# A change to a kernel

A Trainium2 kernel in raw Bass for eight cores. Each change is traced through the code before it is run; then its result is given, and at the end why.

## The inputs

From the reference program:

~~~python
kernel_name = 'mk_adj_resnorm_d1_adj_r2_6a1ece'
_drawn_inputs = setup_inputs
def setup_inputs(seed: int=0):
    np.random.seed(seed)
    _w = jnp.asarray
    def _rec_inputs():
        import jax
        import jax.numpy as jnp
        _gk = jax.random.key(seed)
        x = -9.806e-05 + 1 * jax.random.normal(jax.random.fold_in(_gk, 1), (8192, 128), jnp.float32)
        _a = jax.random.bernoulli(jax.random.fold_in(_gk, 2), 0.00195312, (8192, 8192))
        _a = jnp.logical_or(_a, jnp.eye(8192, dtype=bool))
        _af = _a.astype(jnp.float32)
        adj = _af
        return (x, adj)
    x, adj = _rec_inputs()
    def _L0_gnn_setup():
        import jax, jax.numpy as jnp
        import numpy as np
        N, F_IN, HEADS, F_OUT = (2048, 128, 4, 32)
        DENSITY = 0.05
        key = jax.random.key(seed)
        k_x, k_adj, k_w, k_as, k_ad, k_b = jax.random.split(key, 6)
        x = jax.random.normal(k_x, (N, F_IN), dtype=jnp.float32)
        adj = (jax.random.uniform(k_adj, (N, N)) < DENSITY).astype(jnp.float32)
        adj = jnp.maximum(adj, jnp.eye(N, dtype=jnp.float32))
        weight = jax.random.normal(k_w, (HEADS * F_OUT, F_IN), dtype=jnp.float32) * 0.1
        att_src = jax.random.normal(k_as, (1, HEADS, F_OUT), dtype=jnp.float32) * 0.1
        att_dst = jax.random.normal(k_ad, (1, HEADS, F_OUT), dtype=jnp.float32) * 0.1
        bias = jax.random.normal(k_b, (HEADS * F_OUT,), dtype=jnp.float32) * 0.1
        return {'x': x, 'adj_matrix': adj, 'weight': weight, 'att_src': att_src, 'att_dst': att_dst, 'bias': bias}
    _L0_gnn_all = _L0_gnn_setup()
    _L0_gnn_in = {k: v for k, v in _L0_gnn_all.items() if k in ('weight', 'att_src', 'att_dst', 'bias')}
    del _L0_gnn_all
    return {'x': x, 'adj': adj, 'L0_gnn_weight': _L0_gnn_in['weight'], 'L0_gnn_att_src': _L0_gnn_in['att_src'], 'L0_gnn_att_dst': _L0_gnn_in['att_dst'], 'L0_gnn_bias': _L0_gnn_in['bias']}
def setup_inputs(seed=0):
    import zlib
    import numpy as np
    out = dict(_drawn_inputs(seed))
    spreads = {}
    factors = {}
    for name, (base, spread) in spreads.items():
        noise = np.random.default_rng([zlib.crc32(name.encode()), seed]).standard_normal(out[name].shape)
        drawn = base * np.exp(spread * noise) if base else spread * noise
        out[name] = jnp.asarray(drawn.astype(out[name].dtype))
    for name, factor in factors.items():
        out[name] = (out[name] * factor).astype(out[name].dtype)
    return out
~~~

## The kernel

This version passes the check below.

~~~python
import numpy as np
import concourse.bass as bass
from concourse import mybir
from contextlib import ExitStack
F32 = mybir.dt.float32
F16 = mybir.dt.float16
F8 = mybir.dt.float8e4
I32 = mybir.dt.int32
ALU = mybir.AluOpType
ACT = mybir.ActivationFunctionType
AX = mybir.AxisListType
CORES = 8
P = 128
UT = 2
def gat_residual_layernorm(nc, xT, x_own, adj, weights, att_cols, bias, out):
    FEAT, N = xT.shape
    OWN = x_own.shape[0]
    HEADS = 4
    PASSES = 2
    HP = HEADS // PASSES
    FO = FEAT // HEADS
    TILES = N // P
    BLKS = OWN // P
    UNITS = TILES // UT
    TOTAL = PASSES * UNITS
    VW = FO + 1
    PW = 2 * VW
    HALF = HP * PW
    RW = HP * VW
    SETS = HP + 1
    ROW = HEADS * VW
    BANK = 512
    MAXIMA = HEADS + 2
    HBANK = 4
    HBANKS = 4
    NMASK = 9
    EDGE = [1, 3]
    CH = 4
    CHUNKS = TILES // CH
    PART_TILES = [4, 4] + [8] * (TILES // 8 - 1) + [8] * (TILES // 8) * (PASSES - 1)
    PARTS = len(PART_TILES)
    PART_START = [sum(PART_TILES[:n]) for n in range(PARTS + 1)]
    PART_UNIT = [t // UT for t in PART_START]
    PART_OF = [max(n for n in range(PARTS) if PART_UNIT[n] <= k) for k in range(PASSES * (TILES // UT))]
    WIDE = max(PART_TILES)
    FIRST = PART_TILES[0]
    QC = FIRST * HP
    QU = UT * HP
    NF = 2
    NV = 3
    CAST_FROM = 10
    XLOADS = [512, 512, 1024, 1024, 1024, 1024, 1024, 1024, 512, 512]
    X_AHEAD = 3
    S_EARLY = 14
    DCOLS = ROW + HEADS
    SIGN_SHIFT = 3
    FLAG = 2.0 ** -5
    TOP = 2.0 ** 15
    EPS = 1e-5
    PAIRS = [(j, h) for h in range(HP) for j in range(UT)]
    DBC_AFTER = [1, 2]
    PIECE = BANK
    NEGATED_EARLY = 2
    EARLY_COMPARES = ((4, 0, 0), (5, 0, 1), (6, 1, 0), (7, 1, 1), (8, 2, 0), (9, 2, 1), (10, 3, 0), (11, 3, 1))
    EARLY_SIGNS = ((9, 0), (13, 0), (17, 1), (21, 1), (25, 2), (29, 2))
    FIRST_PACK = 13
    EARLY_UNITS = 4
    LEAD = 2
    ADJ_FIRST = 2
    X_BEFORE_ADJ = 6
    RES_BEHIND = 4
    ADJ_HALF = UNITS // 2
    WEIGHTS_AT = 10
    BIAS_AT = 26
    SUMS_AT = 1
    EARLY_SIGNED = 3
    FIRST_ENDS = 8
    ENDS_AT = 4
    WARM = 28
    WA_WARM = 8
    KEEP_WARM = 12
    GROUPS = [(0, 2), (2, 3), (5, 3)]
    SCALAR_NORMS = 2
    def vector_pairs(k):
        if k < UNITS:
            return PAIRS[:1] if k > 4 and k % 2 else PAIRS[:2]
        if k < UNITS + 5 or k >= TOTAL - 3:
            return PAIRS[:2]
        return PAIRS[:1] if k < UNITS + 14 or k % 2 else PAIRS[:2]
    def scalar_pairs(k):
        return [p for p in PAIRS if p not in vector_pairs(k)]
    ctx = ExitStack()
    with ctx:
        def sb(name, shape, dt):
            return ctx.enter_context(nc.sbuf_tensor(name, shape, dt))
        def sem(name):
            return ctx.enter_context(nc.semaphore(name))
        x_all = sb("x_all", [P, N], F32)
        adj_low = sb("adj_low", [P, ADJ_HALF, UT, OWN], F8)
        adj_high = x_all[:, :].bitcast(F8).rearrange("p (u j m) -> p u j m", u=UNITS - ADJ_HALF, j=UT)
        def adj_unit(u):
            return adj_low[:, u, :, :] if u < ADJ_HALF else adj_high[:, u - ADJ_HALF, :, :]
        mask8 = sb("mask8", [P, NMASK, HP, UT, OWN], F8)
        mask_words = (mask8[:, :, :, :, :].rearrange("p q h j m -> p (q h j m)").bitcast(I32)
                      .rearrange("p (q h w) -> p q h w", q=NMASK, h=HP))
        d_bc = sb("d_bc", [P, HEADS, OWN], F32)
        hp = sb("hp", [P, PASSES, TILES * RW], F32)
        hq = hp[:, :, :].rearrange("p s (q v) -> p (s q) v", v=VW)
        raw = hp[:, 0, 0:BLKS * SETS * 2 * PW].rearrange("p (b k c) -> p b k c", b=BLKS, k=SETS)
        fbuf = sb("fbuf", [P, NF, WIDE * HP, 2, VW], F32)
        vals = sb("vals", [P, NV, 2, WIDE, HALF], F16)
        x_res = sb("x_res", [P, BLKS, FEAT], F32)
        y = sb("y", [P, BLKS, FEAT], F32)
        nmean = sb("nmean", [P, BLKS], F32)
        rden = sb("rden", [P, BLKS, HP], F32)
        stats = sb("stats", [P, BLKS, PASSES, 6], F32)
        mv = sb("mv", [P, BLKS, 2], F32)
        rstd = sb("rstd", [P, BLKS], F32)
        halfpow = sb("halfpow", [P, BLKS], F32)
        bias_bc = sb("bias_bc", [P, FEAT], F32)
        SC = PASSES * TILES * HP
        s_all = sb("s_all", [P, SC], F32)
        neg_s = sb("neg_s", [P, SC], F32)
        s_shift = sb("s_shift", [P, SC], F32)
        e12 = sb("e12", [P, SC, 2], F32)
        d_col = sb("d_col", [P, HEADS, BLKS], F32)
        w_m = sb("w_m", [P, HEADS, BLKS], F32)
        x_top = sb("x_top", [P, len(XLOADS) + 1], F32)
        w_sum = sb("w_sum", [P, 1], F32)
        s_part = sb("s_part", [P, HEADS, 2], F32)
        mx = sb("mx", [P, MAXIMA], F32)
        mx_top = sb("mx_top", [MAXIMA, 1], F32)
        mx_diag = sb("mx_diag", [MAXIMA, MAXIMA], F32)
        mxa = sb("mxa", [P, MAXIMA], F32)
        bound = sb("bound", [P, 1], F32)
        hscale = sb("hscale", [P, 1], F32)
        mx_scale = sb("mx_scale", [MAXIMA, MAXIMA], F32)
        ident = sb("ident", [P, P], F32)
        ones = sb("ones", [MAXIMA, P], F32)
        zeros16 = sb("zeros16", [P, P], F16)
        warm = sb("warm", [P, 2], F32)
        w_in = sb("w_in", [P, 2, FEAT], F32)
        w_rhs = sb("w_rhs", [P, DCOLS], F32)
        w_heads = w_rhs[:, 0:ROW].rearrange("p (h v) -> p h v", h=HEADS)
        head_of = sb("head_of", [P, HEADS], F32)
        att_in = sb("att_in", [P, 2], F32)
        att = sb("att", [P, 2 * HEADS], F32)
        ps = ctx.enter_context(nc.psum_tensor("ps", [P, 8, BANK], F32))
        w_loaded = sem("w_loaded")
        att_loaded = sem("att_loaded")
        bias_loaded = sem("bias_loaded")
        res_loaded = sem("res_loaded")
        x_loaded = [sem(f"x_loaded{i}") for i in range(len(XLOADS))]
        a_loaded = [sem(f"a_loaded{i}") for i in range(UNITS)]
        out_stored = sem("out_stored")
        pool_const = sem("pool_const")
        consts_ready = sem("consts_ready")
        scale_ready = sem("scale_ready")
        half_ready = sem("half_ready")
        att_ready = sem("att_ready")
        wa_ready = sem("wa_ready")
        wa_copied = sem("wa_copied")
        dcol_copied = sem("dcol_copied")
        dbc_ready = sem("dbc_ready")
        dbc_scalar = sem("dbc_scalar")
        dbc_vector = sem("dbc_vector")
        h_ready = sem("h_ready")
        h_copied = sem("h_copied")
        s_copied = sem("s_copied")
        negated = sem("negated")
        reduced = sem("reduced")
        mx_ready = sem("mx_ready")
        mxT_ready = sem("mxT_ready")
        diag_ready = sem("diag_ready")
        mxa_ready = sem("mxa_ready")
        shifted = sem("shifted")
        ones_set = sem("ones_set")
        exps_ready = sem("exps_ready")
        exps_scaled = sem("exps_scaled")
        weights_ready = sem("weights_ready")
        weights_shifted = sem("weights_shifted")
        dve_step = sem("dve_step")
        first_f = sem("first_f")
        first_hi = sem("first_hi")
        first_lo = sem("first_lo")
        f_ready = sem("f_ready")
        hi_ready = sem("hi_ready")
        hi_cast = sem("hi_cast")
        lo_ready = sem("lo_ready")
        compared = sem("compared")
        signs_ready = sem("signs_ready")
        masks_ready = sem("masks_ready")
        units_done = sem("units_done")
        sums_done = sem("sums_done")
        sums_out = sem("sums_out")
        low_out = sem("low_out")
        first_end = sem("first_end")
        res_biased = sem("res_biased")
        zeros_ready = sem("zeros_ready")
        final_step = sem("final_step")
        var_ready = sem("var_ready")
        rstd_ready = sem("rstd_ready")
        nmean_ready = sem("nmean_ready")
        y_scaled = sem("y_scaled")
        y_ready = sem("y_ready")
        starts = [sum(XLOADS[:i]) for i in range(len(XLOADS) + 1)]
        LAST = slice((PASSES - 1) * HP * FO, FEAT)
        def block_sums(b):
            return ps[:, b, 0:SETS * 2 * PW].rearrange("p (k c) -> p k c", k=SETS)
        def totals(own):
            return raw[:, own, HP, 0:RW].rearrange("p b (h v) -> p b h v", h=HP)
        def masked(own, k):
            return raw[:, own, 0:HP, k * VW:(k + 1) * VW]
        def weights_of(own, i):
            return (w_m[:, i * HP:(i + 1) * HP, own].rearrange("p h b -> p b h").unsqueeze(3)
                    .to_broadcast([P, own.stop - own.start, HP, VW]))
        def factors(n, t0, t1):
            return fbuf[:, n % NF, t0 * HP:t1 * HP, :, :].rearrange("p (t h) k v -> p t (h k v)", t=t1 - t0)
        block = ctx.enter_context(nc.Block())
        @block.sync
        def _(sp):
            sp.dma_start(att_in[:, :], att_cols).then_inc(att_loaded, 16)
            for i in range(len(XLOADS)):
                sp.dma_start(x_all[:, starts[i]:starts[i + 1]], xT[:, starts[i]:starts[i + 1]]).then_inc(x_loaded[i], 16)
            sp.dma_start(bias_bc[:, :], bias.partition_broadcast(P)).then_inc(bias_loaded, 16)
            sp.wait_ge(a_loaded[RES_BEHIND], 16)
            sp.dma_start(x_res[:, :, :], x_own.rearrange("(b p) f -> p b f", p=P)).then_inc(res_loaded, 16)
            out_t = out.rearrange("(b p) f -> p b f", p=P)
            scaled = 0
            for e, (b0, nb) in enumerate(GROUPS):
                if e < SCALAR_NORMS:
                    scaled += nb
                    sp.wait_ge(y_scaled, scaled)
                else:
                    sp.wait_ge(y_ready, e - SCALAR_NORMS + 1)
                sp.dma_start(out_t[:, b0:b0 + nb, :], y[:, b0:b0 + nb, :]).then_inc(out_stored, 16)
            sp.wait_ge(out_stored, 16 * len(GROUPS))
        @block.tensor
        def _(pe):
            def zero_products(n, bank):
                for _ in range(n):
                    nc.tensor.matmul(ps[:, bank, 0:P], zeros16[:, :], zeros16[:, :], start=True, stop=True)
            pe.wait_ge(zeros_ready, 1)
            zero_products(WARM, 1)
            pe.wait_ge(w_loaded, 16)
            pe.wait_ge(att_ready, 1)
            nc.tensor.matmul(ps[:, 0, 0:2 * HEADS], w_in[:, 0, :], att[:, :], start=True, stop=True).then_inc(wa_ready, 1)
            zero_products(WA_WARM, 1)
            pe.wait_ge(wa_copied, 1)
            def spread_target(i, bank):
                h, half = divmod(i, 2)
                nc.tensor.matmul(ps[:, bank, :], w_rhs[:, ROW + h:ROW + h + 1].to_broadcast([P, P]),
                                 x_all[:, half * PIECE:(half + 1) * PIECE], start=True, stop=True).then_inc(dbc_ready, 1)
            loads = 0
            for c in range(CHUNKS):
                while starts[loads] < (c + 1) * CH * P:
                    pe.wait_ge(x_loaded[loads], 16)
                    loads += 1
                if c >= HBANKS // 2:
                    pe.wait_ge(h_copied, 2 * (c - HBANKS // 2 + 1))
                cols = DCOLS if c * CH < BLKS else ROW
                for j in range(CH):
                    t = c * CH + j
                    last = nc.tensor.matmul(ps[:, HBANK + (2 * c + j // 2) % HBANKS, j % 2 * DCOLS:j % 2 * DCOLS + cols],
                                            x_all[:, t * P:(t + 1) * P], w_rhs[:, 0:cols], start=True, stop=True)
                    if j % 2:
                        last.then_inc(h_ready, 1)
                if c in DBC_AFTER:
                    h = DBC_AFTER.index(c)
                    spread_target(2 * h, 2 - 2 * h)
                    spread_target(2 * h + 1, 3 - 2 * h)
            pe.wait_ge(dbc_scalar, 2)
            pe.wait_ge(dbc_vector, 2)
            spread_target(4, 2)
            pe.wait_ge(mx_ready, 1)
            nc.tensor.transpose(ps[0:MAXIMA, 0, 0:P], mx[:, :], ident[:, :]).then_inc(mxT_ready, 1)
            spread_target(5, 3)
            pe.wait_ge(diag_ready, 1)
            nc.tensor.matmul(ps[:, 1, 0:MAXIMA], ones[:, :], mx_diag[:, :], start=True, stop=True).then_inc(mxa_ready, 1)
            pe.wait_ge(h_copied, 2 * CHUNKS)
            spread_target(6, 6)
            spread_target(7, 7)
            zero_products(KEEP_WARM, 0)
            def open_block(i, b):
                if i:
                    pe.wait_ge(sums_out, b + 1)
                elif b == 2:
                    pe.wait_ge(dbc_scalar, 4)
                elif b == 6:
                    pe.wait_ge(dbc_vector, 3)
                elif b == 7:
                    pe.wait_ge(dbc_scalar, 5)
                nc.tensor.matmul(ps[:, b, 0:1], zeros16[:, :], zeros16[:, 0:1], start=True, stop=False, skip_group_check=True)
            def close_block(b):
                nc.tensor.matmul(ps[:, b, 0:1], zeros16[:, :], zeros16[:, 0:1],
                                 start=False, stop=True, skip_group_check=True).then_inc(sums_done, 1)
            def await_unit(k):
                if k < PART_UNIT[1]:
                    pe.wait_ge(first_lo, k + 1)
                elif k in PART_UNIT:
                    pe.wait_ge(lo_ready, PART_OF[k])
                pe.wait_ge(masks_ready, k + 1)
            def products(k, b):
                u = k % UNITS
                m = slice(b * P, (b + 1) * P)
                n = PART_OF[k]
                for j in range(UT):
                    v = vals[:, n % NV, :, (k - PART_UNIT[n]) * UT + j, :]
                    nc.tensor.matmul(ps[:, b, HP * 2 * PW:SETS * 2 * PW].rearrange("p (l h v) -> p l h v", l=2, h=HP),
                                     adj_unit(u)[:, j, m], v.rearrange("p l (h w) -> p l h w", h=HP)[:, :, :, 0:VW],
                                     start=False, stop=False, skip_group_check=True)
                    for h in range(HP):
                        last = nc.tensor.matmul(ps[:, b, h * 2 * PW:(h + 1) * 2 * PW].rearrange("p (l w) -> p l w", l=2),
                                                mask8[:, k % NMASK, h, j, m], v[:, :, h * PW:(h + 1) * PW],
                                                start=False, stop=False, skip_group_check=True)
                return last
            for i in range(PASSES):
                for u in range(UNITS - EDGE[i]):
                    k = i * UNITS + u
                    await_unit(k)
                    for b in range(BLKS):
                        if u == 0:
                            open_block(i, b)
                        last = products(k, b)
                    last.then_inc(units_done, 1)
                for b in range(BLKS):
                    for u in range(UNITS - EDGE[i], UNITS):
                        k = i * UNITS + u
                        if b == 0:
                            await_unit(k)
                        last = products(k, b)
                        if b == BLKS - 1:
                            last.then_inc(units_done, 1)
                    close_block(b)
        @block.scalar
        def _(act):
            act.dma_start(w_in[:, :, :], weights).then_inc(w_loaded, 16)
            act.wait_ge(consts_ready, 1)
            nc.scalar.activation(warm[:, 1:2], ident[:, 0:1], ACT.Exp)
            def sign(k, j, h):
                i, u = divmod(k, UNITS)
                at = (i * TILES + u * UT + j) * HP + h
                return nc.scalar.activation(mask8[:, k % NMASK, h, j, :], d_bc[:, i * HP + h, :],
                                            ACT.Sign, bias=s_all[:, at:at + 1], saturate=False)
            def copy_target(i, bank):
                h, half = divmod(i, 2)
                act.wait_ge(dbc_ready, i + 1)
                nc.scalar.copy(d_bc[:, h, half * PIECE:(half + 1) * PIECE], ps[:, bank, :]).then_inc(dbc_scalar, 1)
            turn = 0
            for n in range(2 * CHUNKS):
                act.wait_ge(h_ready, n + 1)
                tiles = ps[:, HBANK + n % HBANKS, 0:2 * DCOLS].rearrange("p (t w) -> p t w", t=2)
                if 2 * n < BLKS:
                    nc.scalar.copy(d_col[:, :, 2 * n:2 * n + 2].rearrange("p h t -> p t h"), tiles[:, :, ROW:DCOLS]).then_inc(dcol_copied, 1)
                nc.scalar.copy(hp[:, :, 2 * n * RW:(2 * n + 2) * RW].rearrange("p s (t w) -> p t s w", t=2),
                               tiles[:, :, 0:ROW].rearrange("p t (s w) -> p t s w", s=PASSES)).then_inc(h_copied, 1)
                if n % 2 and n // 2 in DBC_AFTER:
                    copy_target(2 * DBC_AFTER.index(n // 2), 2 - 2 * DBC_AFTER.index(n // 2))
                for at, k in EARLY_SIGNS:
                    if at == n:
                        j, h = scalar_pairs(k)[turn % 2]
                        act.wait_ge(s_copied, 2)
                        act.wait_ge(dbc_vector, h + 1)
                        act.wait_ge(dbc_scalar, h + 1)
                        last = sign(k, j, h)
                        if turn % 2:
                            last.then_inc(signs_ready, 1)
                        turn += 1
            copy_target(4, 2)
            copy_target(5, 3)
            act.wait_ge(shifted, 1)
            nc.scalar.activation(e12[:, 0:QC, 0], s_shift[:, 0:QC], ACT.Exp).then_inc(exps_ready, 1)
            nc.scalar.activation(e12[:, 0:QC, 1], s_shift[:, 0:QC], ACT.Exp, scale=0.2).then_inc(exps_ready, 1)
            def high_parts(n):
                if n >= NV:
                    act.wait_ge(units_done, PART_UNIT[n - NV + 1])
                act.wait_ge(f_ready, n)
                tiles = PART_TILES[n]
                nc.scalar.copy(vals[:, n % NV, 0, 0:tiles, :], factors(n, 0, tiles)).then_inc(hi_ready, 1)
            def signs(k):
                if k >= NMASK:
                    act.wait_ge(units_done, k - NMASK + 1)
                for j, h in scalar_pairs(k):
                    last = sign(k, j, h)
                last.then_inc(signs_ready, 1)
            def evacuate(b):
                act.wait_ge(sums_done, b + 1)
                nc.scalar.copy(raw[:, b, :, :], block_sums(b)).then_inc(sums_out, 1)
            for u in range(FIRST // UT):
                act.wait_ge(first_f, u + 1)
                nc.scalar.copy(vals[:, 0, 0, u * UT:(u + 1) * UT, :], factors(0, u * UT, (u + 1) * UT)).then_inc(first_hi, 1)
            copy_target(7, 7)
            act.wait_ge(shifted, 2)
            nc.scalar.activation(e12[:, QC:SC, 0], s_shift[:, QC:SC], ACT.Exp).then_inc(exps_ready, 1)
            nc.scalar.activation(e12[:, QC:SC, 1], s_shift[:, QC:SC], ACT.Exp, scale=0.2).then_inc(exps_ready, 1)
            high_parts(1)
            for k in range(EARLY_SIGNED, TOTAL):
                if k == UNITS:
                    act.wait_ge(dbc_vector, 3)
                signs(k)
                if k == EARLY_SIGNED:
                    high_parts(2)
                elif k + 3 in PART_UNIT[3:CAST_FROM]:
                    high_parts(PART_OF[k + 3])
                if k == WEIGHTS_AT + 1:
                    act.wait_ge(weights_shifted, 1)
                    nc.scalar.activation(w_m[:, :, :], w_m[:, :, :], ACT.Exp, scale=0.8).then_inc(weights_ready, 1)
                if k == UNITS + SUMS_AT:
                    for b in range(BLKS):
                        evacuate(b)
            def scale_group(e):
                b0, nb = GROUPS[e]
                act.wait_ge(nmean_ready, e + 1)
                for o in range(b0, b0 + nb):
                    nc.scalar.activation(y[:, o, :], y[:, o, :], ACT.Identity, bias=nmean[:, o:o + 1],
                                         scale=rstd[:, o:o + 1]).then_inc(y_scaled, 1)
            act.wait_ge(first_end, FIRST_ENDS)
            for b0, nb in GROUPS:
                for b in range(b0, b0 + nb):
                    act.wait_ge(sums_done, BLKS + b + 1)
                    nc.scalar.copy(raw[:, b, :, PW:2 * PW], block_sums(b)[:, :, PW:2 * PW]).then_inc(low_out, 1)
            for e in range(SCALAR_NORMS):
                scale_group(e)
        @block.vector
        def _(dve):
            steps = [0]
            def link(ins):
                steps[0] += 1
                ins.then_inc(dve_step, 1)
                dve.wait_ge(dve_step, steps[0])
            nc.vector.memset(zeros16[:, :], 0.0).then_inc(zeros_ready, 1)
            nc.vector.memset(ones[:, :], 1.0)
            nc.vector.memset(x_top[:, len(XLOADS):len(XLOADS) + 1], 1.0)
            dve.wait_ge(consts_ready, 1)
            dve.wait_ge(att_loaded, 16)
            for k in range(2):
                last = nc.vector.tensor_scalar(att[:, k * HEADS:(k + 1) * HEADS], head_of[:, :], att_in[:, k:k + 1], None, ALU.mult)
            last.then_inc(att_ready, 1)
            dve.wait_ge(w_loaded, 16)
            nc.vector.tensor_copy(w_heads[:, :, 0:FO], w_in[:, 1, :].rearrange("f (h v) -> f h v", h=HEADS))
            dve.wait_ge(wa_ready, 1)
            nc.vector.tensor_copy(w_heads[:, :, FO], ps[:, 0, 0:HEADS])
            nc.vector.tensor_copy(w_rhs[:, ROW:DCOLS], ps[:, 0, HEADS:2 * HEADS]).then_inc(wa_copied, 1)
            link(nc.vector.tensor_reduce(w_sum[:, :], w_in[:, 0, :], axis=AX.X, op=ALU.add, apply_absolute_value=True))
            nc.vector.tensor_scalar(mx[:, HEADS + 1:MAXIMA], w_sum[:, :], 1.0, None, ALU.max)
            s_tiles = s_all[:, :].rearrange("p (s t h) -> p s t h", s=PASSES, h=HP)
            s_in_hp = hq[:, :, FO].rearrange("p (s t h) -> p s t h", s=PASSES, h=HP)
            def largest_s(t0, t1, to):
                return nc.vector.tensor_reduce(s_part[:, :, to].rearrange("p (s h) -> p s h", s=PASSES),
                                               s_in_hp[:, :, t0:t1, :].rearrange("p s t h -> p s h t"), axis=AX.X, op=ALU.max)
            def compare(k, pairs):
                i, u = divmod(k, UNITS)
                for j, h in pairs:
                    at = (i * TILES + u * UT + j) * HP + h
                    last = nc.vector.tensor_scalar(mask8[:, k % NMASK, h, j, :], d_bc[:, i * HP + h, :],
                                                   neg_s[:, at:at + 1], 0.5, ALU.is_gt, ALU.subtract, saturate=False)
                return last
            def pack_unit(k):
                if k < UNITS:
                    dve.wait_ge(a_loaded[k], 16)
                dve.wait_ge(compared, k + 1)
                dve.wait_ge(signs_ready, k + 1)
                flags = mask_words[:, k % NMASK, :, :]
                adj_words = adj_unit(k % UNITS).rearrange("p j m -> p (j m)").bitcast(I32)
                nc.vector.scalar_tensor_tensor(flags, flags, SIGN_SHIFT,
                                               adj_words.unsqueeze(1).to_broadcast([P, HP, UT * OWN // 4]),
                                               ALU.logical_shift_right, ALU.bitwise_and).then_inc(masks_ready, 1)
            def negate_s(t0, t1, i):
                at = slice((i * TILES + t0) * HP, (i * TILES + t1) * HP)
                return nc.vector.tensor_scalar(neg_s[:, at], s_all[:, at], -1.0, None, ALU.mult)
            loads = 0
            for c in range(CHUNKS):
                while loads < len(XLOADS) and starts[loads] < min((c + X_AHEAD) * CH * P, N):
                    dve.wait_ge(x_loaded[loads], 16)
                    nc.vector.tensor_reduce(x_top[:, loads:loads + 1], x_all[:, starts[loads]:starts[loads + 1]], axis=AX.X,
                                            op=ALU.max, apply_absolute_value=True).then_inc(reduced, 1)
                    loads += 1
                dve.wait_ge(h_copied, 2 * (c + 1))
                if c == CHUNKS - 1:
                    largest_s(S_EARLY * CH, TILES, 1).then_inc(reduced, 1)
                nc.vector.tensor_copy(s_tiles[:, :, c * CH:(c + 1) * CH, :], s_in_hp[:, :, c * CH:(c + 1) * CH, :]).then_inc(s_copied, 1)
                if c in DBC_AFTER:
                    h = DBC_AFTER.index(c)
                    dve.wait_ge(dbc_ready, 2 * h + 2)
                    nc.vector.tensor_copy(d_bc[:, h, PIECE:OWN], ps[:, 3 - 2 * h, :]).then_inc(dbc_vector, 1)
                if c == S_EARLY - 1:
                    largest_s(0, S_EARLY * CH, 0).then_inc(reduced, 1)
                if c == NEGATED_EARLY:
                    dve.wait_ge(s_copied, EARLY_UNITS * UT // CH)
                    negate_s(0, EARLY_UNITS * UT, 0).then_inc(negated, 1)
                for at, k, pair in EARLY_COMPARES:
                    if at == c:
                        dve.wait_ge(negated, 1)
                        j, h = vector_pairs(k)[pair]
                        dve.wait_ge(dbc_scalar, h + 1)
                        dve.wait_ge(dbc_vector, h + 1)
                        last = compare(k, [(j, h)])
                        if pair == len(vector_pairs(k)) - 1:
                            last.then_inc(compared, 1)
                if c == FIRST_PACK:
                    pack_unit(0)
                if c == CHUNKS - 2:
                    dve.wait_ge(reduced, len(XLOADS) + 1)
                    nc.vector.tensor_reduce(mx[:, HEADS:HEADS + 1], x_top[:, :], axis=AX.X, op=ALU.max)
            dve.wait_ge(reduced, len(XLOADS) + 2)
            nc.vector.tensor_reduce(mx[:, 0:HEADS], s_part[:, :, :], axis=AX.X, op=ALU.max).then_inc(mx_ready, 1)
            dve.wait_ge(s_copied, CHUNKS)
            negate_s(EARLY_UNITS * UT, TILES, 0)
            negate_s(0, TILES, 1).then_inc(negated, 1)
            dve.wait_ge(mxT_ready, 1)
            dve.wait_ge(scale_ready, 1)
            link(nc.vector.tensor_reduce(mx_top[:, :], ps[0:MAXIMA, 0, 0:P], axis=AX.X, op=ALU.max))
            nc.vector.tensor_scalar(mx_diag[:, :], mx_scale[:, :], mx_top[:, :], None, ALU.mult).then_inc(diag_ready, 1)
            dve.wait_ge(mxa_ready, 1)
            def shift(maxima, t0, t1, passes):
                return nc.vector.tensor_tensor(
                    s_shift[:, :].rearrange("p (s t h) -> p s t h", s=PASSES, h=HP)[:, passes, t0:t1, :], s_tiles[:, passes, t0:t1, :],
                    maxima.rearrange("p (s h) -> p s h", s=PASSES)[:, passes, :].unsqueeze(2)
                    .to_broadcast([P, passes.stop - passes.start, t1 - t0, HP]), ALU.subtract)
            shift(ps[:, 1, 0:HEADS], 0, CH, slice(0, 1)).then_inc(shifted, 1)
            link(nc.vector.tensor_copy(mxa[:, :], ps[:, 1, 0:MAXIMA]))
            link(nc.vector.tensor_tensor(bound[:, :], mxa[:, HEADS:HEADS + 1], mxa[:, HEADS + 1:MAXIMA], ALU.mult))
            link(nc.vector.reciprocal(hscale[:, :], bound[:, :]))
            dve.wait_ge(ones_set, 1)
            dve.wait_ge(exps_ready, 2)
            for u in range(FIRST // UT):
                pairs = slice(u * QU, (u + 1) * QU)
                for k in range(2):
                    last = nc.vector.scalar_tensor_tensor(fbuf[:, 0, pairs, k, :], hq[:, pairs, :], hscale[:, :],
                                                          e12[:, pairs, k].unsqueeze(2).to_broadcast([P, QU, VW]), ALU.mult, ALU.mult)
                last.then_inc(first_f, 1)
            def first_low_parts(u):
                tiles = slice(u * UT, (u + 1) * UT)
                dve.wait_ge(first_hi, u + 1)
                nc.vector.tensor_tensor(vals[:, 0, 1, tiles, :], factors(0, u * UT, (u + 1) * UT),
                                        vals[:, 0, 0, tiles, :], ALU.subtract).then_inc(first_lo, 1)
            first_low_parts(0)
            shift(mxa[:, 0:HEADS], CH, TILES, slice(0, 1))
            shift(mxa[:, 0:HEADS], 0, TILES, slice(1, PASSES)).then_inc(shifted, 1)
            first_low_parts(1)
            dve.wait_ge(dbc_ready, 7)
            nc.vector.tensor_copy(d_bc[:, 3, 0:PIECE], ps[:, 6, :]).then_inc(dbc_vector, 1)
            def low_parts(n):
                if n < CAST_FROM:
                    dve.wait_ge(hi_ready, n)
                else:
                    dve.wait_ge(hi_cast, 16 * (n - CAST_FROM + 1))
                tiles = PART_TILES[n]
                nc.vector.tensor_tensor(vals[:, n % NV, 1, 0:tiles, :], factors(n, 0, tiles),
                                        vals[:, n % NV, 0, 0:tiles, :], ALU.subtract).then_inc(lo_ready, 1)
            def product(n):
                if n == NF:
                    dve.wait_ge(first_lo, FIRST // UT)
                elif n > NF:
                    dve.wait_ge(lo_ready, n - NF)
                q = slice(PART_START[n] * HP, PART_START[n + 1] * HP)
                shape = [P, q.stop - q.start, 2, VW]
                nc.vector.tensor_tensor(fbuf[:, n % NF, 0:shape[1], :, :], hq[:, q, :].unsqueeze(2).to_broadcast(shape),
                                        e12[:, q, :].unsqueeze(3).to_broadcast(shape), ALU.mult).then_inc(f_ready, 1)
            def compare_unit(k):
                if k >= TOTAL:
                    return
                if k >= NMASK:
                    dve.wait_ge(units_done, k - NMASK + 1)
                if k == UNITS:
                    dve.wait_ge(dbc_scalar, 5)
                    dve.wait_ge(dbc_vector, 3)
                compare(k, vector_pairs(k)).then_inc(compared, 1)
            everything = slice(0, BLKS)
            first = y[:, :, 0:HP * FO].rearrange("p b (h v) -> p b h v", h=HP)
            def end_first_pass(at):
                total = totals(everything)
                if at == 0:
                    dve.wait_ge(sums_out, BLKS)
                    last = nc.vector.tensor_tensor(raw[:, :, :, 0:PW], raw[:, :, :, 0:PW], raw[:, :, :, PW:2 * PW], ALU.add)
                elif at == 1:
                    dve.wait_ge(first_end, 1)
                    for h in range(HP):
                        last = nc.vector.scalar_tensor_tensor(total[:, :, h, :], total[:, :, h, :], FLAG, masked(everything, 0)[:, :, h, :],
                                                              ALU.mult, ALU.subtract)
                elif at == 2:
                    dve.wait_ge(weights_ready, 1)
                    dve.wait_ge(first_end, 2)
                    last = nc.vector.tensor_tensor(total, total, weights_of(everything, 0), ALU.mult)
                elif at == 3:
                    dve.wait_ge(first_end, 3)
                    last = nc.vector.tensor_tensor(total, total, masked(everything, 1), ALU.add)
                elif at == 4:
                    dve.wait_ge(first_end, 4)
                    last = nc.vector.reciprocal(rden[:, :, :], total[:, :, :, FO])
                elif at == 5:
                    dve.wait_ge(first_end, 5)
                    last = nc.vector.tensor_tensor(first, total[:, :, :, 0:FO], rden[:, :, :].unsqueeze(3).to_broadcast([P, BLKS, HP, FO]), ALU.mult)
                elif at == 6:
                    dve.wait_ge(res_biased, 1)
                    dve.wait_ge(first_end, 6)
                    last = nc.vector.tensor_tensor(y[:, :, 0:HP * FO], y[:, :, 0:HP * FO], x_res[:, :, 0:HP * FO], ALU.add)
                else:
                    dve.wait_ge(first_end, 7)
                    for b in range(BLKS):
                        last = nc.vector.bn_stats(stats[:, b, 0, :], y[:, b, 0:HP * FO])
                last.then_inc(first_end, 1)
            dve.wait_ge(exps_ready, 4)
            nc.vector.tensor_scalar(e12[:, QC:SC, :], e12[:, QC:SC, :], hscale[:, :], None, ALU.mult).then_inc(exps_scaled, 1)
            dve.wait_ge(exps_scaled, 1)
            product(1)
            dve.wait_ge(negated, 2)
            pack_unit(1)
            low_parts(1)
            product(2)
            for k in range(2, TOTAL):
                compare_unit(k + LEAD)
                if k == WEIGHTS_AT:
                    dve.wait_ge(dcol_copied, BLKS // 2)
                    nc.vector.tensor_tensor(w_m[:, :, :], d_col[:, :, :], mxa[:, 0:HEADS].unsqueeze(2).to_broadcast([P, HEADS, BLKS]),
                                            ALU.add).then_inc(weights_shifted, 1)
                if k == BIAS_AT:
                    dve.wait_ge(bias_loaded, 16)
                    dve.wait_ge(res_loaded, 16)
                    nc.vector.tensor_tensor(x_res[:, :, :], x_res[:, :, :], bias_bc[:, :].unsqueeze(1).to_broadcast([P, BLKS, FEAT]),
                                            ALU.add).then_inc(res_biased, 1)
                if k + 1 in PART_UNIT[2:PARTS]:
                    n = PART_OF[k + 1]
                    low_parts(n)
                    if n + 1 < PARTS:
                        product(n + 1)
                pack_unit(k)
                if 0 <= k - UNITS - ENDS_AT < FIRST_ENDS:
                    end_first_pass(k - UNITS - ENDS_AT)
            done = [0]
            done_of = [0] * len(GROUPS)
            def step(e, ins):
                done[0] += 1
                done_of[e] = done[0]
                ins.then_inc(final_step, 1)
            def after_step(e):
                dve.wait_ge(final_step, done_of[e])
            def own_of(e):
                b0, nb = GROUPS[e]
                return slice(b0, b0 + nb)
            def add_parts(e):
                own = own_of(e)
                dve.wait_ge(low_out, own.stop)
                sums = ps[:, own, 0:SETS * 2 * PW].rearrange("p b (k c) -> p b k c", k=SETS)
                step(e, nc.vector.tensor_tensor(raw[:, own, :, 0:PW], sums[:, :, :, 0:PW], raw[:, own, :, PW:2 * PW], ALU.add))
            def subtract_masked(e):
                own = own_of(e)
                after_step(e)
                for h in range(HP):
                    last = nc.vector.scalar_tensor_tensor(totals(own)[:, :, h, :], totals(own)[:, :, h, :], FLAG,
                                                          masked(own, 0)[:, :, h, :], ALU.mult, ALU.subtract)
                step(e, last)
            def weigh(e):
                own = own_of(e)
                after_step(e)
                step(e, nc.vector.tensor_tensor(totals(own), totals(own), weights_of(own, PASSES - 1), ALU.mult))
            def add_masked(e):
                own = own_of(e)
                after_step(e)
                step(e, nc.vector.tensor_tensor(totals(own), totals(own), masked(own, 1), ALU.add))
            def invert(e):
                own = own_of(e)
                after_step(e)
                step(e, nc.vector.reciprocal(rden[:, own, :], totals(own)[:, :, :, FO]))
            def divide(e):
                own = own_of(e)
                after_step(e)
                step(e, nc.vector.tensor_tensor(y[:, own, LAST].rearrange("p b (h v) -> p b h v", h=HP), totals(own)[:, :, :, 0:FO],
                                                rden[:, own, :].unsqueeze(3).to_broadcast([P, own.stop - own.start, HP, FO]), ALU.mult))
            def residual(e):
                own = own_of(e)
                after_step(e)
                step(e, nc.vector.tensor_tensor(y[:, own, LAST], y[:, own, LAST], x_res[:, own, LAST], ALU.add))
            def moments(e):
                own = own_of(e)
                after_step(e)
                for b in range(own.start, own.stop):
                    last = nc.vector.bn_stats(stats[:, b, PASSES - 1, :], y[:, b, LAST])
                step(e, last)
            def variance(e):
                own = own_of(e)
                after_step(e)
                for b in range(own.start, own.stop):
                    last = nc.vector.bn_aggr(mv[:, b, :], stats[:, b, :, :].rearrange("p s c -> p (s c)"))
                step(e, last)
            def add_eps(e):
                own = own_of(e)
                after_step(e)
                nc.vector.tensor_scalar(rstd[:, own], mv[:, own, 1], EPS, None, ALU.add).then_inc(var_ready, 1)
            def negate_mean(e):
                own = own_of(e)
                dve.wait_ge(rstd_ready, e + 1)
                nc.vector.scalar_tensor_tensor(nmean[:, own], mv[:, own, 0], -1.0, rstd[:, own], ALU.mult, ALU.mult).then_inc(nmean_ready, 1)
            def normalize(e):
                own = own_of(e)
                dve.wait_ge(rstd_ready, e + 1)
                for b in range(own.start, own.stop):
                    last = nc.vector.tensor_scalar(y[:, b, :], y[:, b, :], mv[:, b, 0:1], rstd[:, b:b + 1], ALU.subtract, ALU.mult)
                last.then_inc(y_ready, 1)
            add_parts(0)
            subtract_masked(0)
            for e in range(len(GROUPS)):
                for stage in (weigh, add_masked, invert, divide, residual, moments, variance, add_eps):
                    stage(e)
                if e + 1 < len(GROUPS):
                    add_parts(e + 1)
                    subtract_masked(e + 1)
                if e < SCALAR_NORMS:
                    negate_mean(e)
                else:
                    normalize(e)
        @block.gpsimd
        def _(pool):
            nc.gpsimd.memset(ident[:, :], 0.0)
            nc.gpsimd.memset(head_of[:, :], 1.0).then_inc(pool_const, 1)
            pool.wait_ge(pool_const, 1)
            nc.gpsimd.affine_select(out=ident[:, :], in_=ident[:, :], compare_op=ALU.not_equal, fill=1.0, base=0,
                                    pattern=[[-1, P]], channel_multiplier=1)
            nc.gpsimd.affine_select(out=head_of[:, :], in_=head_of[:, :], compare_op=ALU.is_ge, fill=0.0, base=0,
                                    pattern=[[-FO, HEADS]], channel_multiplier=1).then_inc(pool_const, 1)
            pool.wait_ge(pool_const, 2)
            nc.gpsimd.affine_select(out=head_of[:, :], in_=head_of[:, :], compare_op=ALU.is_ge, fill=0.0, base=FO - 1,
                                    pattern=[[FO, HEADS]], channel_multiplier=-1).then_inc(consts_ready, 1)
            nc.gpsimd.tensor_copy(mx_scale[:, :], ident[0:MAXIMA, 0:MAXIMA]).then_inc(pool_const, 1)
            pool.wait_ge(pool_const, 3)
            nc.gpsimd.tensor_scalar(mx_scale[:, HEADS:HEADS + 1], mx_scale[:, HEADS:HEADS + 1], 1.0 / TOP, None, ALU.mult).then_inc(scale_ready, 1)
            nc.gpsimd.memset(halfpow[:, :], -0.5).then_inc(half_ready, 1)
            def load(u):
                pool.dma_start(adj_unit(u), adj[u]).then_inc(a_loaded[u], 16)
            pool.wait_ge(x_loaded[X_BEFORE_ADJ], 16)
            for u in range(ADJ_FIRST):
                load(u)
            pool.wait_ge(x_loaded[len(XLOADS) - 1], 16)
            for u in range(ADJ_FIRST, ADJ_HALF):
                load(u)
            pool.wait_ge(s_copied, CHUNKS)
            nc.gpsimd.memset(hq[:, :, FO], 1.0).then_inc(ones_set, 1)
            pool.wait_ge(reduced, len(XLOADS))
            pool.wait_ge(h_ready, 2 * CHUNKS)
            pool.wait_ge(dbc_ready, 2 * HEADS)
            for u in range(ADJ_HALF, UNITS):
                load(u)
            for n in range(CAST_FROM, PARTS):
                pool.wait_ge(f_ready, n)
                pool.wait_ge(units_done, PART_UNIT[n - NV + 1])
                tiles = PART_TILES[n]
                pool.dma_start(vals[:, n % NV, 0, 0:tiles, :], factors(n, 0, tiles)).then_inc(hi_cast, 16)
            pool.wait_ge(half_ready, 1)
            for e, (b0, nb) in enumerate(GROUPS):
                pool.wait_ge(var_ready, e + 1)
                nc.gpsimd.tensor_tensor(rstd[:, b0:b0 + nb], rstd[:, b0:b0 + nb], halfpow[:, b0:b0 + nb], ALU.pow).then_inc(rstd_ready, 1)
_ORDER = ["xT", "x_own", "adj", "weights", "att", "bias"]
def kernel(x, adj, L0_gnn_weight, L0_gnn_att_src, L0_gnn_att_dst, L0_gnn_bias):
    import concourse.bacc as bacc
    from concourse.bass_utils import run_bass_kernel_spmd
    x, adj, weight = np.asarray(x), np.asarray(adj), np.asarray(L0_gnn_weight)
    n, feat = x.shape
    own = n // CORES
    common = {
        "weights": np.ascontiguousarray(np.stack([weight, weight.T], axis=1)),
        "att": np.ascontiguousarray(np.stack([np.asarray(L0_gnn_att_src).reshape(feat),
                                              np.asarray(L0_gnn_att_dst).reshape(feat)], axis=1)),
        "bias": np.ascontiguousarray(np.asarray(L0_gnn_bias)),
    }
    maps = []
    for c in range(CORES):
        mine = slice(c * own, (c + 1) * own)
        order = (np.arange(n) + c * own) % n
        a = adj[order, mine].reshape(n // (UT * P), UT, P, own).transpose(0, 2, 1, 3)
        maps.append(dict(common, xT=np.ascontiguousarray(x[order].T), x_own=np.ascontiguousarray(x[mine]),
                         adj=np.ascontiguousarray(a)))
    nc = bacc.Bacc("TRN2", target_bir_lowering=False, num_devices=1)
    args = [nc.dram_tensor(f"in_{name}", maps[0][name].shape, mybir.dt.from_np(maps[0][name].dtype), kind="ExternalInput").ap()
            for name in _ORDER]
    args.append(nc.dram_tensor("out", (own, feat), F32, kind="ExternalOutput").ap())
    gat_residual_layernorm(nc, *args)
    r = run_bass_kernel_spmd(nc, [{f"in_{name}": a for name, a in m.items()} for m in maps], core_ids=list(range(CORES)))
    return np.concatenate([r.results[c]["out"] for c in range(CORES)], axis=0)
~~~

## The check

Each version is built for the chip and then run in the instruction-level simulator with its race detector on. The run must end, and the outputs must be finite and agree with the reference within bounds. A version can fail by a data race, a semaphore race, a deadlock, NaN or inf, wrong values, a read of memory that it has not written, or a refusal by the build. The simulator fills memory that was never written with NaN and refuses most reads of bytes that still belong to an earlier tile.

## Change 1, to the kernel above

~~~diff
--- before.py
+++ after.py
@@ -48,7 +48,7 @@
     QU = UT * HP
     NF = 2
     NV = 3
-    CAST_FROM = 10
+    CAST_FROM = 12
     XLOADS = [512, 512, 1024, 1024, 1024, 1024, 1024, 1024, 512, 512]
     X_AHEAD = 3
     S_EARLY = 14
@@ -74,8 +74,9 @@
     BIAS_AT = 26
     SUMS_AT = 1
     EARLY_SIGNED = 3
-    FIRST_ENDS = 8
-    ENDS_AT = 4
+    FIRST_ENDS = 2
+    INVERT_AT = 11
+    MOMENTS_AT = 15
     WARM = 28
     WA_WARM = 8
     KEEP_WARM = 12
@@ -86,7 +87,7 @@
             return PAIRS[:1] if k > 4 and k % 2 else PAIRS[:2]
         if k < UNITS + 5 or k >= TOTAL - 3:
             return PAIRS[:2]
-        return PAIRS[:1] if k < UNITS + 14 or k % 2 else PAIRS[:2]
+        return PAIRS[:1] if k % 2 else PAIRS[:2]
     def scalar_pairs(k):
         return [p for p in PAIRS if p not in vector_pairs(k)]
     ctx = ExitStack()
@@ -195,6 +196,7 @@
         sums_out = sem("sums_out")
         low_out = sem("low_out")
         first_end = sem("first_end")
+        pool_end = sem("pool_end")
         res_biased = sem("res_biased")
         zeros_ready = sem("zeros_ready")
         final_step = sem("final_step")
@@ -214,6 +216,8 @@
         def weights_of(own, i):
             return (w_m[:, i * HP:(i + 1) * HP, own].rearrange("p h b -> p b h").unsqueeze(3)
                     .to_broadcast([P, own.stop - own.start, HP, VW]))
+        everything = slice(0, BLKS)
+        first = y[:, :, 0:HP * FO].rearrange("p b (h v) -> p b h v", h=HP)
         def factors(n, t0, t1):
             return fbuf[:, n % NF, t0 * HP:t1 * HP, :, :].rearrange("p (t h) k v -> p t (h k v)", t=t1 - t0)
         block = ctx.enter_context(nc.Block())
@@ -566,39 +570,13 @@
                     dve.wait_ge(dbc_scalar, 5)
                     dve.wait_ge(dbc_vector, 3)
                 compare(k, vector_pairs(k)).then_inc(compared, 1)
-            everything = slice(0, BLKS)
-            first = y[:, :, 0:HP * FO].rearrange("p b (h v) -> p b h v", h=HP)
-            def end_first_pass(at):
-                total = totals(everything)
-                if at == 0:
-                    dve.wait_ge(sums_out, BLKS)
-                    last = nc.vector.tensor_tensor(raw[:, :, :, 0:PW], raw[:, :, :, 0:PW], raw[:, :, :, PW:2 * PW], ALU.add)
-                elif at == 1:
-                    dve.wait_ge(first_end, 1)
-                    for h in range(HP):
-                        last = nc.vector.scalar_tensor_tensor(total[:, :, h, :], total[:, :, h, :], FLAG, masked(everything, 0)[:, :, h, :],
-                                                              ALU.mult, ALU.subtract)
-                elif at == 2:
-                    dve.wait_ge(weights_ready, 1)
-                    dve.wait_ge(first_end, 2)
-                    last = nc.vector.tensor_tensor(total, total, weights_of(everything, 0), ALU.mult)
-                elif at == 3:
-                    dve.wait_ge(first_end, 3)
-                    last = nc.vector.tensor_tensor(total, total, masked(everything, 1), ALU.add)
-                elif at == 4:
-                    dve.wait_ge(first_end, 4)
-                    last = nc.vector.reciprocal(rden[:, :, :], total[:, :, :, FO])
-                elif at == 5:
-                    dve.wait_ge(first_end, 5)
-                    last = nc.vector.tensor_tensor(first, total[:, :, :, 0:FO], rden[:, :, :].unsqueeze(3).to_broadcast([P, BLKS, HP, FO]), ALU.mult)
-                elif at == 6:
-                    dve.wait_ge(res_biased, 1)
-                    dve.wait_ge(first_end, 6)
-                    last = nc.vector.tensor_tensor(y[:, :, 0:HP * FO], y[:, :, 0:HP * FO], x_res[:, :, 0:HP * FO], ALU.add)
-                else:
-                    dve.wait_ge(first_end, 7)
-                    for b in range(BLKS):
-                        last = nc.vector.bn_stats(stats[:, b, 0, :], y[:, b, 0:HP * FO])
+            def invert_first():
+                dve.wait_ge(pool_end, 5)
+                nc.vector.reciprocal(rden[:, :, :], totals(everything)[:, :, :, FO]).then_inc(first_end, 1)
+            def first_moments():
+                dve.wait_ge(pool_end, 7)
+                for b in range(BLKS):
+                    last = nc.vector.bn_stats(stats[:, b, 0, :], y[:, b, 0:HP * FO])
                 last.then_inc(first_end, 1)
             dve.wait_ge(exps_ready, 4)
             nc.vector.tensor_scalar(e12[:, QC:SC, :], e12[:, QC:SC, :], hscale[:, :], None, ALU.mult).then_inc(exps_scaled, 1)
@@ -625,8 +603,10 @@
                     if n + 1 < PARTS:
                         product(n + 1)
                 pack_unit(k)
-                if 0 <= k - UNITS - ENDS_AT < FIRST_ENDS:
-                    end_first_pass(k - UNITS - ENDS_AT)
+                if k == UNITS + INVERT_AT:
+                    invert_first()
+                if k == UNITS + MOMENTS_AT:
+                    first_moments()
             done = [0]
             done_of = [0] * len(GROUPS)
             def step(e, ins):
@@ -740,6 +720,24 @@
             pool.wait_ge(dbc_ready, 2 * HEADS)
             for u in range(ADJ_HALF, UNITS):
                 load(u)
+            total = totals(everything)
+            pool.wait_ge(sums_out, BLKS)
+            nc.gpsimd.tensor_tensor(raw[:, :, :, 0:PW], raw[:, :, :, 0:PW], raw[:, :, :, PW:2 * PW], ALU.add).then_inc(pool_end, 1)
+            pool.wait_ge(pool_end, 1)
+            nc.gpsimd.tensor_scalar(total, total, FLAG, None, ALU.mult).then_inc(pool_end, 1)
+            pool.wait_ge(pool_end, 2)
+            nc.gpsimd.tensor_tensor(total, total, masked(everything, 0), ALU.subtract).then_inc(pool_end, 1)
+            pool.wait_ge(weights_ready, 1)
+            pool.wait_ge(pool_end, 3)
+            nc.gpsimd.tensor_tensor(total, total, weights_of(everything, 0), ALU.mult).then_inc(pool_end, 1)
+            pool.wait_ge(pool_end, 4)
+            nc.gpsimd.tensor_tensor(total, total, masked(everything, 1), ALU.add).then_inc(pool_end, 1)
+            pool.wait_ge(first_end, 1)
+            nc.gpsimd.tensor_tensor(first, total[:, :, :, 0:FO], rden[:, :, :].unsqueeze(3).to_broadcast([P, BLKS, HP, FO]),
+                                    ALU.mult).then_inc(pool_end, 1)
+            pool.wait_ge(res_biased, 1)
+            pool.wait_ge(pool_end, 6)
+            nc.gpsimd.tensor_tensor(y[:, :, 0:HP * FO], y[:, :, 0:HP * FO], x_res[:, :, 0:HP * FO], ALU.add).then_inc(pool_end, 1)
             for n in range(CAST_FROM, PARTS):
                 pool.wait_ge(f_ready, n)
                 pool.wait_ge(units_done, PART_UNIT[n - NV + 1])
~~~

### Trace

1. Hunks in diff order.
 - `CAST_FROM` goes from 10 to 12. It touches `vals`, `hi_ready` and `hi_cast`, the slice `PART_UNIT[3:CAST_FROM]` and the Pool cast loop.
 - `FIRST_ENDS` becomes 2; `INVERT_AT = 11` and `MOMENTS_AT = 15` are new, and `ENDS_AT` goes.
 - `vector_pairs` gives Vector two pairs on even k from UNITS+5 on. It touches `mask8`, `compared` and `signs_ready`.
 - A semaphore `pool_end` is added.
 - `everything` and `first` move to the outer function.
 - `end_first_pass` leaves Vector. `invert_first` and `first_moments` replace it, incrementing `first_end`.
 - Two calls follow `pack_unit(k)` in the Vector loop.
 - Seven GpSimd instructions on `raw`, `rden`, `y`, `x_res` and `w_m` go between the adjacency loads and the cast loop.

2. Numbers needed later. TILES = 64, UT = 2, UNITS = 32, TOTAL = 64, BLKS = 8, PASSES = 2. `PART_TILES` is [4, 4], then 7 eights, then 8 eights, so PARTS = 17. `PART_START` is 0, 4, 8, 16, 24, 32, 40, 48, 56, 64, 72, 80, 88, 96, 104, 112, 120, 128. `PART_UNIT` is 0, 2, 4, 8, 12, 16, 20, 24, 28, 32, 36, 40, 44, 48, 52, 56, 60, 64. Part 9 begins at unit 32, part 10 at 36, part 11 at 40, part 12 at 44.

3. `CAST_FROM = 12` on Scalar. `elif k + 3 in PART_UNIT[3:CAST_FROM]` covers 8 to 40, so k = 5, 9, ..., 33, 37. At k = 33, `high_parts(10)` waits `units_done` 28 and `f_ready` 10; `product(10)` is issued at Vector k = 31. At k = 37, `high_parts(11)` waits `units_done` 32 and `f_ready` 11; `product(11)` is issued at Vector k = 35. Calls 1 to 11 each give one `hi_ready`, so `dve.wait_ge(hi_ready, n)` for n = 10 at k = 35 and n = 11 at k = 39 is met by the matching call. Can Scalar stall at k = 33 on `evacuate`? It waits for `sums_done` up to 8, which needs masks through unit 31. Signs of unit 31 are already issued and Vector packs 31 without anything from Scalar k ≥ 33. Both added casts are reached.

4. The pair split. For k = 37, k % 2 is 1, so one Vector pair and three Scalar pairs; for k = 38, two and two. Both `compare` and `signs` take their pairs from the same function, `scalar_pairs` is never empty, and `EARLY_COMPARES` and `EARLY_SIGNS` name only k below 32. Each pair is still written exactly once, and `pack_unit` waits for both counts.

5. Operands of the Pool instructions. `raw`, `w_m`, `rden`, `y` and `x_res` all lie in SBUF, so the Trainium skill's rule that GpSimd has no PSUM access ("PSUM — Partial Sum Buffer") is kept. Shapes: `total` is [128, 8, 2, 33], `masked(everything, 0)` is [128, 8, 2, 33], `weights_of` broadcasts to [128, 8, 2, 33], and `first` is [128, 8, 2, 32]. They match, all in fp32. The arithmetic FLAG * total - masked is unchanged in split form.

6. Ordering inside the chain. Does each Pool instruction wait for the one before it? `pool_end` goes 1, 2, 3, 4, 5 with waits at 1, 2, 3, 4; the fifth is awaited by Vector's `dve.wait_ge(pool_end, 5)`, whose reciprocal then gives `first_end` 1. The divide reads after that wait, and the residual add waits `pool_end` 6. Sources: `sums_out` 8 from Scalar at k = 33, `weights_ready` from Scalar k = 11, `res_biased` from Vector k = 26. No unordered access shows. Later writers of `raw` wait too: Scalar on `first_end` 2, which follows `pool_end` 7.

7. Does the chain block anything queued behind it on Pool? The cast loop comes after all seven instructions, in program order: `pool.wait_ge(first_end, 1)` stands before `for n in range(CAST_FROM, PARTS)`. So the first cast, n = 12, whose DMA does `.then_inc(hi_cast, 16)`, cannot be issued until `first_end` is 1. Who increments `first_end`? Only `invert_first` and `first_moments`, both on Vector.

8. When does Vector reach `invert_first`? `if k == UNITS + INVERT_AT` is k = 43, and the call stands after `pack_unit(k)`. Body of k = 43 in order:
 - `compare_unit(45)` waits `units_done` 37, which PE can reach: masks through 42 are packed and part 11 is ready.
 - `if k + 1 in PART_UNIT[2:PARTS]`: 44 is in the list, as part 12, so n = 12.
 - `low_parts(12)`: n < CAST_FROM is 12 < 12, false, so `dve.wait_ge(hi_cast, 16 * (n - CAST_FROM + 1))` waits for 16.
 - Only then come `product(13)`, `pack_unit(43)` and `invert_first()`.

 Vector thus waits at k = 43 for `hi_cast` 16.

9. Is there another source for either count? `hi_cast` has a single incrementer, the Pool DMA of the cast loop. `first_end` has no incrementer on Scalar, PE or sync. Pool executes its waits in order, so no later cast can pass the blocked wait. The cycle is: Vector (k = 43, `hi_cast` ≥ 16) waits on Pool, and Pool (divide, `first_end` ≥ 1) waits on Vector's reciprocal, which sits later in the same iteration. Neither depends on timing. The earlier `low_parts` call, on trip k = 39, does not help: there `low_parts(11)` uses `hi_ready`, and `invert_first` is not yet due.

10. What stops with it. PE finishes unit 42 and waits for `masks_ready` 44; Scalar runs on with signs until its `units_done` wait; sync waits on `y_scaled`. Nothing further reaches `out`.

11. Could another fault be met before that point? `raw` overlaps the pass-0 part of `hp`: 8 × 3 × 132 = 3168 of 4224 columns. Pool writes it after `sums_out` 8, and the last product reading pass 0, `product(8)`, is issued at Vector k = 27. Its result `f_ready` 8 is consumed by Scalar's `high_parts(8)` before `evacuate`, so the overlap is ordered. The moved names `everything` and `first` are defined before any engine block uses them. No earlier fault appears.

12. Weighing. The circular wait at Vector k = 43 is certain on every schedule, and the pieces before it are ordered and legal. The forecast is that the run stops with Vector waiting for `hi_cast` and Pool waiting for `first_end`.

Verdict before the run: it deadlocks (chance of passing: 2 in 100).

### Result

The version deadlocked.

~~~text
DeadlockException: Deadlock detected!
simulate(): machine quiescent with 55 timeline(s) still parked — deadlock:
  core 0 I-2387: parked on SemWait { wait: SyncWait { sync_type: semaphore, id: 183, ant_name: Some("masks_ready"), wait_mode: sem_ge_imm, wait_value: Some(44), wait_reg: None }, receive_overhead_ns: 29 }
  core 0 I-2404: parked on Dev
~~~

## Trying a fix

Steps 8 and 9 found it: the tensor queue's `masks_ready` 44 is the increment of `pack_unit(43)`, stuck behind `hi_cast` 16. The second parked entry is cut off. The reciprocal must precede `low_parts(12)`; `INVERT_AT = 10` does that and keeps Pool's chain and casts in place.

~~~diff
--- before.py
+++ after.py
@@ -76,5 +76,5 @@
     EARLY_SIGNED = 3
     FIRST_ENDS = 2
-    INVERT_AT = 11
+    INVERT_AT = 10
     MOMENTS_AT = 15
     WARM = 28
~~~

At k = 42 the reciprocal needs only `pool_end` 5, whose sources are `sums_out` 8, `weights_ready` 1 and earlier Pool work. Pool then divides, adds and issues cast 12: `f_ready` 12 comes from k = 39 and `units_done` 36 needs no later pack. `first_moments` at k = 47 needs `pool_end` 7, already ahead of the casts. The remaining risk is a race in the new Pool instructions that the deadlock hid; the counts checked show none. Chance of passing: 88 in 100.

The patched version passed the check.

The run confirms that the patch cures the circular wait; the patched version was not run on a chip. Pool's seven instructions, the pair split and the later `CAST_FROM` all stay; only one trip of slack before the reciprocal is given up. "The reciprocal must precede `low_parts(12)`" is too strong: cast 12 could instead be issued ahead of `pool.wait_ge(first_end, 1)`. No run tested the other hunks singly.

## Why change 1 failed

The deciding rule comes from the code: each engine meets its waits in program order. Before the change the first pass was finished on Vector alone, so Pool's stream held no wait on `first_end` ahead of the cast loop, and no cast could be held by a later Vector instruction.

A chip would hang too (not run): the Trainium skill's "Debugging Trainium Hangs" lists unsatisfiable semaphore waits as a cause.

The trace in hindsight. Steps 7 to 9 decided the case and hold.

Step 11 is false in one number: "`product(8)`, is issued at Vector k = 27". `product(8)` is called with n = 7, when k + 1 = 24, so at k = 23; k = 27 issues `product(9)`. Its conclusion stands, because Scalar's `high_parts(8)` at k = 25 waits for `f_ready` 8 before `evacuate` at k = 33.

The patched version keeps the pair split, the moved casts and the Pool operands of steps 3 to 6, so the check accepts those together. No step rested on left-out lines.

To carry over. When work is moved onto another engine's in-order stream ahead of transfers that the first engine awaits, list both engines' waits in program order at the trip where they meet, and check that the two counts are not each produced behind the other's wait.
